# First-layernorm and V-projection phase: later token tiles transposed by DMA through a new staging buffer, input loads moved to the GpSimd queue, and the projection schedule interleaved

A Trainium2 kernel in raw Bass for eight cores, reviewed for correctness before it was run.

## The reference

~~~python
import numpy as np
import jax
import jax.numpy as jnp
def _softmax(x, axis=-1):
    return jax.nn.softmax(x, axis=axis)
def _gelu(x):
    return jax.nn.gelu(x, approximate=True)
def _silu(x):
    return jax.nn.silu(x)
def _sigmoid(x):
    return jax.nn.sigmoid(x)
def _layernorm(x, axis=-1, eps=1e-5):
    m = jnp.mean(x, axis=axis, keepdims=True)
    v = jnp.var(x, axis=axis, keepdims=True)
    return (x - m) / jnp.sqrt(v + eps)
def _scatter_add(tgt, idx, src, axis=0):
    return tgt.at[idx].add(src)
def _segment_sum(src, seg, n):
    return jax.ops.segment_sum(src, seg, n)
kernel_name = 'mk_sandwich_d1_jaxref_2048_1ad3da'
def setup_inputs(seed: int = 0):
    np.random.seed(seed)
    _w = jnp.asarray
    def _L0_attn_setup():
        import jax, jax.numpy as jnp
        import numpy as np
        HIDDEN_DIM = 2048
        NUM_HEADS = 16
        HEAD_DIM = HIDDEN_DIM // NUM_HEADS
        key = jax.random.key(seed)
        ks = jax.random.split(key, 5)
        B, S, D = (1, 2048, HIDDEN_DIM)
        scale = 1.0 / np.sqrt(D)
        return {'x': jax.random.normal(ks[0], (B, S, D), dtype=jnp.float32), 'w_q': jax.random.normal(ks[1], (D, D), dtype=jnp.float32) * scale, 'w_k': jax.random.normal(ks[2], (D, D), dtype=jnp.float32) * scale, 'w_v': jax.random.normal(ks[3], (D, D), dtype=jnp.float32) * scale, 'w_o': jax.random.normal(ks[4], (D, D), dtype=jnp.float32) * scale}
    _L0_attn_in = _L0_attn_setup()
    def _L0_ffn_setup():
        import jax, jax.numpy as jnp
        import numpy as np
        DIM_IN = 2048
        DIM_HIDDEN = 8192
        key = jax.random.key(seed)
        k_x, k_g, k_u, k_d = jax.random.split(key, 4)
        s_in = 1.0 / np.sqrt(DIM_IN)
        s_hid = 1.0 / np.sqrt(DIM_HIDDEN)
        x = jax.random.normal(k_x, (4, 2048, DIM_IN), dtype=jnp.float32)
        w_gate = jax.random.uniform(k_g, (DIM_HIDDEN, DIM_IN), jnp.float32, -s_in, s_in)
        w_up = jax.random.uniform(k_u, (DIM_HIDDEN, DIM_IN), jnp.float32, -s_in, s_in)
        w_down = jax.random.uniform(k_d, (DIM_IN, DIM_HIDDEN), jnp.float32, -s_hid, s_hid)
        return {'x': x, 'w_gate': w_gate, 'w_up': w_up, 'w_down': w_down}
    _L0_ffn_in = _L0_ffn_setup()
    _d = {
        "L0_attn_x": _L0_attn_in["x"],
        "L0_attn_w_q": _L0_attn_in["w_q"],
        "L0_attn_w_k": _L0_attn_in["w_k"],
        "L0_attn_w_v": _L0_attn_in["w_v"],
        "L0_attn_w_o": _L0_attn_in["w_o"],
        "L0_ffn_w_gate": _L0_ffn_in["w_gate"],
        "L0_ffn_w_up": _L0_ffn_in["w_up"],
        "L0_ffn_w_down": _L0_ffn_in["w_down"],
    }
    _x0 = _d["L0_attn_x"]
    _d["L0_attn_x"] = jax.random.normal(jax.random.fold_in(jax.random.key(seed), 1), (4, 2048, 2048), dtype=_x0.dtype)
    del _x0
    return _d
def reference(L0_attn_x, L0_attn_w_q, L0_attn_w_k, L0_attn_w_v, L0_attn_w_o, L0_ffn_w_gate, L0_ffn_w_up, L0_ffn_w_down):
    def _L0_attn_ref(x, w_q, w_k, w_v, w_o):
        import jax, jax.numpy as jnp
        import numpy as np
        HIDDEN_DIM = 2048
        NUM_HEADS = 16
        HEAD_DIM = HIDDEN_DIM // NUM_HEADS
        B, S, D = x.shape
        H, Hd = (NUM_HEADS, HEAD_DIM)
        q = (x @ w_q.T).reshape(B, S, H, Hd)
        k = (x @ w_k.T).reshape(B, S, H, Hd)
        v = (x @ w_v.T).reshape(B, S, H, Hd)
        scale = 1.0 / np.sqrt(Hd).astype(np.float32)
        scores = jnp.einsum('bqhd,bkhd->bhqk', q, k) * scale
        p = jax.nn.softmax(scores, axis=-1)
        o = jnp.einsum('bhqk,bkhd->bqhd', p, v).reshape(B, S, D)
        return o @ w_o.T
    def _L0_ffn_ref(x, w_gate, w_up, w_down):
        import jax, jax.numpy as jnp
        import numpy as np
        DIM_IN = 2048
        DIM_HIDDEN = 8192
        gate = jnp.einsum('bsd,hd->bsh', x, w_gate)
        up = jnp.einsum('bsd,hd->bsh', x, w_up)
        gated = jax.nn.silu(gate) * up
        return jnp.einsum('bsh,dh->bsd', gated, w_down)
    x = L0_attn_x
    x = x + _layernorm(_L0_attn_ref(_layernorm(x, axis=-1), L0_attn_w_q, L0_attn_w_k, L0_attn_w_v, L0_attn_w_o), axis=-1)
    x = x + _layernorm(_L0_ffn_ref(_layernorm(x, axis=-1), L0_ffn_w_gate, L0_ffn_w_up, L0_ffn_w_down), axis=-1)
    return x
~~~

## The kernel before

This version passed the check below.

~~~python
import contextlib
import numpy as np
import concourse.bass as bass
import concourse.mybir as mybir
from concourse.bass_utils import run_bass_kernel_spmd
F32 = mybir.dt.float32
BF16 = mybir.dt.bfloat16
U8 = mybir.dt.uint8
AF = mybir.ActivationFunctionType
ALU = mybir.AluOpType
D = 2048
S = 2048
NQ = 1024
H = 16
NKC = 16
NTC = 16
NQC = 8
NHC = 64
EPS = 1e-5
QK = float(np.float32(1.0) / np.float32(np.sqrt(128.0)))
SH = 3.0
LN1T_O = 0
VT_O = 65536
OT_O = 131072
W_O = 163840
R_O = W_O + 12288
C_O = R_O + 34816
class Ctr:
    __slots__ = ("s", "n")
    def __init__(self, s):
        self.s = s
        self.n = 0
class Buf:
    __slots__ = ("h", "wid")
    def __init__(self, h, wid):
        self.h = h
        self.wid = wid
    def __call__(self, off, *dims):
        return bass.AP(self.h, off, [[self.wid, 128]] + [list(d) for d in dims])
    def r(self, off, n):
        return bass.AP(self.h, off, [[self.wid, 128], [1, n]])
def build_nc():
    nc = bass.Bass("TRN2", target_bir_lowering=False)
    xb = nc.dram_tensor("xb", [S, D], F32, kind="ExternalInput").ap()
    wq = nc.dram_tensor("wq", [H, 128, D], F32, kind="ExternalInput").ap()
    wk = nc.dram_tensor("wk", [H, 128, D], F32, kind="ExternalInput").ap()
    wv = nc.dram_tensor("wv", [4, 4, 128, D], F32, kind="ExternalInput").ap()
    wo = nc.dram_tensor("wo", [NKC, 128, D], F32, kind="ExternalInput").ap()
    wg = nc.dram_tensor("wg", [NHC, 128, D], F32, kind="ExternalInput").ap()
    wu = nc.dram_tensor("wu", [NHC, 128, D], F32, kind="ExternalInput").ap()
    wd = nc.dram_tensor("wd", [4, 16, 128, D], F32, kind="ExternalInput").ap()
    idn = nc.dram_tensor("idn", [128, 128], F32, kind="ExternalInput").ap()
    x2s = nc.dram_tensor("x2s", [NQ, D], F32).ap()
    out = nc.dram_tensor("out", [NQ, D], F32, kind="ExternalOutput").ap()
    es = contextlib.ExitStack()
    def at(name, off, wid, dt):
        with contextlib.ExitStack() as st:
            if off:
                st.enter_context(nc.sbuf_tensor("pad_" + name, [128, off], U8))
            h = st.enter_context(nc.sbuf_tensor(name, [128, wid], dt))
        return Buf(h, wid)
    PS = Buf(es.enter_context(nc.psum_tensor("ps", [128, 4096], F32)), 4096)
    LN1T = at("ln1t", LN1T_O, 32768, BF16)
    VT = at("vt", VT_O, 32768, BF16)
    OT = at("ot", OT_O, 16384, BF16)
    XS = [at("xs%d" % i, o, 2048, F32) for i, o in enumerate(
        (OT_O, OT_O + 8192, OT_O + 16384, VT_O + 49152, VT_O + 57344))]
    XN = at("xn", OT_O + 24576, 4096, BF16)
    W = at("w", W_O, 6144, BF16)
    WV = at("wvs", R_O, 16384, BF16)
    KT = at("kt", R_O, 4096, BF16)
    QT = at("qt", R_O + 8192, 2048, BF16)
    PT = at("pt", R_O + 12288, 5120, BF16)
    TA = at("ta", R_O + 22528, 1024, BF16)
    TB = at("tb", R_O + 24576, 1024, BF16)
    RB = at("rb", R_O + 26624, 1024, BF16)
    REC = at("rec", R_O + 28672, 512, F32)
    RECL = at("recl", LN1T_O + 61440, 512, F32)
    PVC = at("pvc", R_O + 30720, 1024, F32)
    TC0 = at("tc0", OT_O + 30720, 1024, BF16)
    IDENT = at("ident", C_O, 128, BF16)
    ONES = at("ones", C_O + 256, 128, BF16)
    ST = at("st", C_O + 512, 48, F32)
    MV = at("mv", C_O + 704, 8, F32)
    SDV = at("sdv", C_O + 736, 8, F32)
    FS = at("fs", C_O + 768, 192, F32)
    KON = at("kon", C_O + 1536, 3, F32)
    WO = [at("wo0", VT_O, 8192, BF16), at("wo1", VT_O + 16384, 8192, BF16),
          at("wo2", VT_O + 32768, 8192, BF16)]
    WOL = [at("wo12", W_O + 8192, 2048, BF16), at("wo13", W_O, 2048, BF16),
           at("wo14", LN1T_O + 12288, 2048, BF16), at("wo15", W_O + 4096, 2048, BF16)]
    XR = at("xr", LN1T_O + 16384, 6144, F32)
    XN3 = at("xn3", LN1T_O + 40960, 6144, BF16)
    TT = at("tt", LN1T_O + 53248, 2048, F32)
    LN3T = at("ln3t", R_O, 16384, BF16)
    WE = [at("we%d" % i, W_O + 4096 * i, 2048, BF16) for i in range(3)]
    WE += [at("we%d" % (3 + i), OT_O + 4096 * i, 2048, BF16) for i in range(3)]
    WX = [at("wx%d" % i, o, 2048, BF16) for i, o in enumerate(
        [LN1T_O + 4096 * i for i in range(3)] + [VT_O + 49152 + 4096 * i for i in range(4)])]
    SIL = at("sil", OT_O + 12288, 2048, F32)
    RING = at("ring", OT_O, 16384, BF16)
    GA = at("ga", VT_O, 32768, BF16)
    GB = at("gb", LN1T_O, 32768, BF16)
    FO = at("fo", R_O, 12288, BF16)
    X2 = [at("x2_0", R_O + 24576, 2048, F32), at("x2_1", W_O, 2048, F32)]
    X2 += [at("x2_%d" % (2 + i), VT_O + 8192 * i, 2048, F32) for i in range(6)]
    def G(hc, off, n):
        return GA.r(1024 * hc + off, n) if hc < 32 else GB.r(1024 * (hc - 32) + off, n)
    def C(name):
        return Ctr(es.enter_context(nc.semaphore(name)))
    ops = {"t": [], "v": [], "s": [], "g": [], "y": []}
    past = {}
    def op(e, f, ctr=None, k=1):
        if ctr is None:
            ops[e].append(f)
            return None
        ctr.n += k
        ops[e].append(lambda eng, f=f, s=ctr.s, k=k: f(eng).then_inc(s, k))
        return ctr, ctr.n
    def wt(e, *toks):
        for tok in toks:
            if tok is None:
                continue
            c, v = tok
            if past.get((e, c), 0) >= v:
                continue
            past[(e, c)] = v
            ops[e].append(lambda eng, s=c.s, v=v: eng.wait_ge(s, v))
    def dma(e, dst, src, ctr):
        return op(e, lambda eng: eng.dma_start(dst, src), ctr, 16)
    def mm(dst, lhsT, rhs, start, stop, ctr=None):
        return op("t", lambda e: e.matmul(dst, lhsT, rhs, start=start, stop=stop), ctr)
    def act(dst, src, fn, ctr, bias=0.0, scale=1.0):
        return op("s", lambda e: e.activation(dst, src, fn, bias=bias, scale=scale), ctr)
    def copy_s(dst, src, ctr):
        return op("s", lambda e: e.activation(dst, src, AF.Copy), ctr)
    def tadd(dst, a, b, ctr):
        def f(e):
            with nc.allow_low_precision("bf16 softmax denominator tree"):
                return e.tensor_tensor(dst, a, b, ALU.add)
        return op("v", f, ctr)
    dI = C("dI")
    vK = C("vK")
    k_ident = dma("g", IDENT.r(0, 128), idn[:, :], dI)
    op("v", lambda e: e.memset(ONES.r(0, 128), 1.0))
    op("v", lambda e: e.memset(KON.r(0, 1), EPS))
    k_const = op("v", lambda e: e.memset(KON.r(1, 1), -SH), vK)
    wt("s", k_const)
    EPSC = KON.r(0, 1)
    op("s", lambda e: e.activation(KON.r(2, 1), EPSC, AF.Sqrt))
    NEGSH = KON.r(1, 1)
    dX = [C("dX%d" % i) for i in range(5)]
    dWV = [[C("dWV%d%d" % (i, c)) for c in range(4)] for i in range(2)]
    dW = [C("dW%d" % i) for i in range(3)]
    vB = C("vB")
    vM = C("vM")
    sSD = C("sSD")
    vRS = C("vRS")
    vXN = C("vXN")
    tT = C("tT")
    sT = C("sT")
    tV = C("tV")
    sV = C("sV")
    tG = C("tG")
    x_in, aggr, xnorm, xt_pe, lnt = {}, {}, {}, {}, {}
    bank_free = {b: None for b in range(8)}
    def x_load(tc):
        if tc >= 5:
            wt("y", xnorm[tc - 5])
        x_in[tc] = dma("y", XS[tc % 5].r(0, 2048), xb[tc * 128:(tc + 1) * 128, :], dX[tc % 5])
    def row_aggr(p):
        wt("v", (vB, vB.n))
        return op("v", lambda e: e.bn_aggr(MV.r(p * 2, 2), ST.r(p * 24, 24)), vM)
    def row_rstd(p, tok):
        wt("s", tok)
        sd = act(SDV.r(p * 2, 1), MV.r(p * 2 + 1, 1), AF.Sqrt, sSD, bias=EPSC)
        wt("v", sd)
        rs = op("v", lambda e: e.reciprocal(SDV.r(p * 2 + 1, 1), SDV.r(p * 2, 1)), vRS)
        wt("v", rs)
        return rs
    def x_stats(tc):
        p, xs = tc % 2, XS[tc % 5]
        wt("v", x_in[tc], aggr.get(tc - 2))
        for c in range(4):
            op("v", lambda e, c=c: e.bn_stats(ST.r(p * 24 + c * 6, 6), xs.r(c * 512, 512)), vB)
        aggr[tc] = row_aggr(p)
    def x_norm(tc):
        p, xs = tc % 2, XS[tc % 5]
        row_rstd(p, aggr[tc])
        if tc >= 2:
            wt("v", xt_pe[tc - 2])
        xnorm[tc] = op("v", lambda e: e.tensor_scalar(
            XN.r(p * 2048, 2048), xs.r(0, 2048), MV.r(p * 2, 1), SDV.r(p * 2 + 1, 1),
            ALU.subtract, ALU.mult), vXN)
    def x_transpose(tc):
        if tc == 0:
            wt("t", k_ident)
        wt("t", xnorm[tc])
        for q in range(4):
            wt("t", bank_free[q])
            for i in range(4):
                kc = 4 * q + i
                tok = mm(PS.r(q * 512 + i * 128, 128), XN.r((tc % 2) * 2048 + kc * 128, 128),
                         IDENT.r(0, 128), True, True, tT if i == 3 else None)
            wt("s", tok)
            bank_free[q] = copy_s(LN1T(4 * q * 2048 + tc * 128, (2048, 4), (1, 128)),
                                  PS(q * 512, (128, 4), (1, 128)), sT)
        xt_pe[tc] = tok
        lnt[tc] = bank_free[3]
    wv_in = {}
    def wv_load(g, after=(None, None, None, None)):
        for c in range(4):
            if g >= 2:
                wt("g", v_pe[(NTC - 1, g - 2)])
            wt("g", after[c])
            wv_in[(g, c)] = dma("g", WV.r((g % 2) * 8192 + c * 2048, 2048), wv[g, c, :, :], dWV[g % 2][c])
    v_pe = {}
    v_sb = {}
    v_bank = {}
    def v_part(tc, g, c):
        if c == 0:
            v_bank[(tc, g)] = 4 + len(v_bank) % 4
            wt("t", lnt[tc], bank_free[v_bank[(tc, g)]])
        b = v_bank[(tc, g)]
        wt("t", wv_in[(g, c)])
        for kc in range(4 * c, 4 * c + 4):
            tok = mm(PS.r(b * 512, 512), LN1T.r(kc * 2048 + tc * 128, 128),
                     WV.r((g % 2) * 8192 + kc * 512, 512), kc == 0, kc == NKC - 1,
                     tV if kc == NKC - 1 else None)
        if c == 3:
            v_pe[(tc, g)] = tok
    def v_out(tc, g):
        b = v_bank[(tc, g)]
        wt("s", v_pe[(tc, g)])
        bank_free[b] = v_sb[g] = copy_s(VT.r(g * 8192 + tc * 512, 512), PS.r(b * 512, 512), sV)
    def v_proj(tc, g):
        for c in range(4):
            v_part(tc, g, c)
        v_out(tc, g)
    w_in = {}
    w_done = {}
    def w_load(m):
        wt("g", w_done.get(m - 3))
        src = wq if m % 2 == 0 else wk
        w_in[m] = dma("g", W.r((m % 3) * 2048, 2048), src[m // 2, :, :], dW[m % 3])
    def x_norm_behind(tc):
        if tc < NTC:
            x_stats(tc)
        x_norm(tc - 1)
        if tc + 4 < NTC:
            x_load(tc + 4)
    for tc in range(5):
        x_load(tc)
    wv_load(0, [x_in[tc] for tc in range(4)])
    def x_at_once(tc):
        x_stats(tc)
        x_norm(tc)
        x_load(tc + 5)
    for tc in range(4):
        x_at_once(tc)
        x_transpose(tc)
        if tc:
            for t in range(tc):
                v_part(t, 0, tc - 1)
            for c in range(tc):
                v_part(tc, 0, c)
    x_at_once(4)
    x_transpose(4)
    x_at_once(5)
    for t in range(4):
        v_part(t, 0, 3)
        v_out(t, 0)
    for k in range(4, NTC):
        if k == 4:
            x_at_once(6)
            x_stats(7)
        elif k + 3 <= NTC:
            x_norm_behind(k + 3)
        if k + 1 < NTC:
            x_transpose(k + 1)
        v_proj(k, 0)
    wv_load(1, [x_in[tc] for tc in (7, 9, 11, 13)])
    wt("g", x_in[NTC - 1])
    for m in range(3):
        w_load(m)
    for g in (1, 2, 3):
        if g >= 2:
            wv_load(g)
        for tc in range(NTC):
            v_proj(tc, g)
    sG = C("sG")
    tS = C("tS")
    sE = C("sE")
    tPV = C("tPV")
    sPV = C("sPV")
    vT = C("vT")
    vR = C("vR")
    tD = C("tD")
    vRec = C("vRec")
    vO = C("vO")
    tO = C("tO")
    dWO = [C("dWO%d" % i) for i in range(7)]
    k_sb, q_sb = {}, {}
    rot = [0]
    def next_bank():
        rot[0] += 1
        return 6 + (rot[0] - 1) % 2
    def proj_group(h, gi):
        b = next_bank()
        m = 2 * h if gi < 2 else 2 * h + 1
        t0 = 512 * gi if gi < 2 else 512 * (gi - 2)
        for kc in range(NKC):
            if kc == 0:
                wt("t", bank_free[b], w_in[m])
            last = kc == NKC - 1
            tok = mm(PS.r(b * 512, 512), W.r((m % 3) * 2048 + kc * 128, 128),
                     LN1T.r(kc * 2048 + t0, 512), kc == 0, last, tG if last else None)
            if last:
                w_done[m] = tok
                wt("s", tok)
                if gi < 2:
                    dst = QT.r((h % 2) * 1024 + t0, 512)
                else:
                    dst = KT.r((h % 2) * 2048 + t0, 512)
                bank_free[b] = copy_s(dst, PS.r(b * 512, 512), sG)
                if gi < 2:
                    q_sb[(h, gi)] = bank_free[b]
                else:
                    k_sb[(h, gi - 2)] = bank_free[b]
            yield
    exp_tok, pv_tok, tree_tok, sum_tok, pvc_tok, o_tok = {}, {}, {}, {}, {}, {}
    def scores(h, i):
        pr = i % 2
        if i == 0:
            wt("t", q_sb[(h, 0)], q_sb[(h, 1)])
            wt("t", bank_free[0], bank_free[1])
        if i == 1:
            wt("t", bank_free[2], bank_free[3])
        if i % 4 == 0:
            wt("t", k_sb[(h, i // 4)])
        n = 16 * h + i
        if n >= 2:
            wt("t", exp_tok[n - 2])
        for hf in range(2):
            tok = mm(PS.r(pr * 1024 + hf * 512, 512), KT.r((h % 2) * 2048 + i * 128, 128),
                     QT.r((h % 2) * 1024 + hf * 512, 512), True, True, tS if hf else None)
        wt("s", tok)
        if n >= 5:
            wt("s", pv_tok[n - 5], tree_tok[(n - 5) // 2])
        exp_tok[n] = act(PT.r((n % 5) * 1024, 1024), PS.r(pr * 1024, 1024), AF.Exp, sE,
                         bias=NEGSH, scale=QK)
        bank_free[2 * pr] = bank_free[2 * pr + 1] = exp_tok[n]
    def pv(h, i):
        n = 16 * h + i
        if i == 0:
            wt("t", v_sb[h // 4], bank_free[4], bank_free[5])
        wt("t", exp_tok[n])
        for hf in range(2):
            tok = mm(PS.r((4 + hf) * 512, 512), VT.r((h // 4) * 8192 + i * 512 + (h % 4) * 128, 128),
                     PT.r((n % 5) * 1024 + hf * 512, 512), i == 0, i == 15, tPV if hf else None)
        pv_tok[n] = tok
        if i == 15:
            wt("s", tok)
            if h >= 1:
                wt("s", o_tok[(h - 1, 1)])
            pvc_tok[h] = copy_s(PVC.r(0, 1024), PS.r(2048, 1024), sPV)
            bank_free[4] = bank_free[5] = pvc_tok[h]
    def tree(h, i):
        n = 16 * h + i
        r = i // 4
        dst = TA if i % 4 == 1 else TB
        wt("v", exp_tok[n], (vT, vT.n), (vR, vR.n))
        tree_tok[n // 2] = tadd(dst.r(0, 1024), PT.r(((n - 1) % 5) * 1024, 1024),
                                PT.r((n % 5) * 1024, 1024), vT)
        if i % 4 != 3:
            return
        wt("v", tree_tok[n // 2])
        part = tadd((TC0 if r == 0 else TA).r(0, 1024), TA.r(0, 1024), TB.r(0, 1024), vT)
        if r == 0:
            return
        wt("v", part)
        if r == 1 and h >= 1:
            wt("v", den_tok[(h - 1, 1)])
        sum_tok[h] = tadd(RB.r(0, 1024), (TC0 if r == 1 else RB).r(0, 1024), TA.r(0, 1024), vR)
    den_tok = {}
    def denominators(h, hf, b):
        wt("t", sum_tok[h], bank_free[b])
        rc = RECL if (h, hf) == (H - 1, 1) else REC
        den_tok[(h, hf)] = tok = mm(PS.r(b * 512, 512), ONES.r(0, 128), RB.r(hf * 512, 512), True, True, tD)
        wt("v", tok, (vO, vO.n))
        bank_free[b] = rec = op("v", lambda e: e.reciprocal(rc.r(0, 512), PS.r(b * 512, 512)), vRec)
        wt("v", rec, pvc_tok[h])
        o_tok[(h, hf)] = op("v", lambda e: e.tensor_tensor(
            OT.r(h * 1024 + hf * 512, 512), PVC.r(hf * 512, 512), rc.r(0, 512), ALU.mult), vO)
    wo_in = {}
    def wo_load(c, tok):
        wt("g", tok)
        wo_in[c] = dma("g", WO[c](0, (2048, 4), (1, 2048)),
                       bass.AP(wo.tensor, c * 4 * 128 * D, [[D, 128], [128 * D, 4], [1, D]]), dWO[c])
    def wo_last(kc, tok):
        wt("g", tok)
        wo_in[kc] = dma("g", WOL[kc - 12].r(0, 2048), wo[kc, :, :], dWO[kc - 9])
    def wo_at(kc, j):
        return WO[kc // 4].r((kc % 4) * 2048 + j * 512, 512) if kc < 12 else WOL[kc - 12].r(j * 512, 512)
    o_pe = {}
    def o_bank(n):
        return [6, 7, 2, 3, 4, 5, 0, 1][n % 8]
    def oproj(n, kc):
        qc, j = n // 4, n % 4
        b = o_bank(n)
        if kc == 0:
            wt("t", bank_free[b])
        wt("t", wo_in[kc // 4 if kc < 12 else kc], o_tok[(kc, 0 if qc < 4 else 1)])
        tok = mm(PS.r(b * 512, 512), OT.r(kc * 1024 + qc * 128, 128),
                 wo_at(kc, j), kc == 0, kc == NKC - 1,
                 tO if kc == NKC - 1 else None)
        if kc == NKC - 1:
            o_pe[n] = tok
    for gi in range(4):
        for _ in proj_group(0, gi):
            pass
    w_load(3)
    def fill_of(h):
        for hh, gi in ((h, 4), (h, 5), (h + 1, 0), (h + 1, 1), (h + 1, 2), (h + 1, 3)):
            if hh == H:
                break
            yield from proj_group(hh, gi)
            if gi == 5 and h + 2 < H:
                w_load(2 * h + 4)
            if gi == 1 and h + 2 < H:
                w_load(2 * h + 5)
            if gi == 5 and h == H - 2:
                wo_last(12, w_done[2 * h + 1])
            if gi == 1 and h == H - 2:
                wo_last(13, w_done[2 * h + 2])
            if gi == 5 and h == H - 1:
                wo_last(14, w_done[2 * h + 1])
                wo_last(15, w_done[2 * h + 1])
        if h == H - 1:
            for n in (0, 1):
                for kc in range(14):
                    oproj(n, kc)
                    yield
    FILL = [6, 5, 5, 6, 5, 5, 8, 8, 6, 5, 5, 6, 5, 5, 8, 8]
    LASTFILL = [6, 5, 5, 6, 5, 5, 3, 3, 3, 3, 3, 3, 3, 3, 2, 2]
    for h in range(H):
        fills = FILL if h < H - 1 else LASTFILL
        fill = fill_of(h)
        for i in range(16):
            scores(h, i)
            if h >= 1 and i in (3, 6):
                denominators(h - 1, 0 if i == 3 else 1, next_bank())
            for _ in range(fills[i]):
                next(fill, None)
            if i >= 2:
                pv(h, i - 2)
            elif h >= 1:
                pv(h - 1, 14 + i)
            if i % 2:
                tree(h, i)
            if i == 1 and h in (4, 8, 12):
                wo_load(h // 4 - 1, pv_tok[16 * h - 1])
        next(fill, None)
    oproj(0, 14)
    pv(H - 1, 14)
    oproj(1, 14)
    pv(H - 1, 15)
    op("s", lambda e: e.activation(KON.r(2, 1), EPSC, AF.Sqrt))
    for kc in range(15):
        oproj(2, kc)
    denominators(H - 1, 0, 0)
    for n in (3, 4):
        for kc in range(15):
            oproj(n, kc)
    dXR = [C("dXR%d" % i) for i in range(3)]
    dXS = [C("dXS%d" % i) for i in range(3)]
    vP = C("vP")
    sTT = C("sTT")
    vAd = C("vAd")
    vN3 = C("vN3")
    dT3 = [C("dT3%d" % i) for i in range(NQC)]
    dWE = [C("dWE%d" % i) for i in range(13)]
    xr_in, x2_st, n3_tok, t3_in, add_tok = {}, {}, {}, {}, {}
    def xr_load(qc):
        sl = qc % 3
        if qc >= 3:
            wt("y", x2_st[qc - 3], n3_tok[qc - 3])
        else:
            wt("y", w_done[2 * H - 1])
        xr_in[qc] = dma("y", XR.r(sl * 2048, 2048), xb[qc * 128:(qc + 1) * 128, :], dXR[sl])
    def o_stats(n):
        b = o_bank(n)
        wt("v", o_pe[n])
        op("v", lambda e: e.bn_stats(ST.r((n % 4) * 6, 6), PS.r(b * 512, 512)), vB)
    def o_chain(qc):
        sl, p = qc % 3, qc % 2
        rs = row_rstd(0, row_aggr(0))
        nm = op("v", lambda e: e.tensor_scalar(MV.r(4, 1), MV.r(0, 1), SDV.r(1, 1), -1.0, ALU.mult, ALU.mult), vP)
        wt("s", nm)
        tt = {}
        for j in range(4):
            n = 4 * qc + j
            wt("s", add_tok.get((qc - 1, j)))
            b = o_bank(n)
            tt[j] = act(TT.r(j * 512, 512), PS.r(b * 512, 512), AF.Identity, sTT,
                          bias=MV.r(4, 1), scale=SDV.r(1, 1))
            bank_free[b] = tt[j]
        wt("v", xr_in[qc])
        def add(j):
            wt("v", tt[j])
            o = sl * 2048 + j * 512
            add_tok[(qc, j)] = op("v", lambda e: e.tensor_tensor(
                XR.r(o, 512), XR.r(o, 512), TT.r(j * 512, 512), ALU.add), vAd)
        def stats(j):
            wt("v", add_tok[(qc, j)])
            op("v", lambda e: e.bn_stats(ST.r(24 + j * 6, 6), XR.r(sl * 2048 + j * 512, 512)), vB)
        add(0)
        add(1)
        stats(0)
        add(2)
        stats(1)
        add(3)
        stats(2)
        stats(3)
        wt("y", add_tok[(qc, 3)])
        x2_st[qc] = dma("y", x2s[qc * 128:(qc + 1) * 128, :], XR.r(sl * 2048, 2048), dXS[sl])
    def o_norm(qc):
        sl = qc % 3
        row_rstd(1, row_aggr(1))
        if qc >= 3:
            wt("v", t3_in[qc - 3])
        n3_tok[qc] = op("v", lambda e: e.tensor_scalar(
            XN3.r(sl * 2048, 2048), XR.r(sl * 2048, 2048), MV.r(2, 1), SDV.r(3, 1),
            ALU.subtract, ALU.mult), vN3)
        if qc + 3 < NQC:
            xr_load(qc + 3)
    def t3(qc):
        wt("s", n3_tok[qc])
        t3_in[qc] = op("s", lambda e: e.dma_start(
            LN3T(qc * 128, (1024, NKC), (1, 128)), XN3.r((qc % 3) * 2048, 2048), transpose=True), dT3[qc], 16)
    we_in, we_done = {}, {}
    def we_buf(m):
        return WX[m] if m < 7 else WE[m % 6]
    def we_load(m, tok=None):
        wt("g", tok, we_done.get(m - 6) if m >= 13 else None)
        src = wg if m % 2 == 0 else wu
        we_in[m] = dma("g", we_buf(m).r(0, 2048), src[m // 2, :, :], dWE[m if m < 7 else 7 + m % 6])
    for qc in range(3):
        xr_load(qc)
    for m in range(3):
        we_load(m, w_done[2 * H - 1])
    for n in range(5):
        oproj(n, 15)
        o_stats(n)
        if n == 3:
            o_chain(0)
    for n in range(5, 4 * NQC):
        qc, j = n // 4, n % 4
        for kc in range(NKC):
            oproj(n, kc)
        o_stats(n)
        if j == 1:
            o_norm(qc - 1)
        if n == 11:
            denominators(H - 1, 1, 1)
        if n in (11, 15, 19, 23):
            we_load(n // 4 + 1, o_pe[n])
        if j == 2:
            t3(qc - 1)
        if j == 3:
            o_chain(qc)
    o_norm(NQC - 1)
    t3(NQC - 1)
    wt("g", o_pe[4 * NQC - 1], t3_in[NQC - 1])
    for m in range(7, 13):
        we_load(m)
    tE = C("tE")
    sS = C("sS")
    vG = C("vG")
    e_n = [0]
    sil_free = {}
    e_pe = [None]
    def eproj(hc, kind, hf, banks):
        m = 2 * hc + kind
        b = banks[e_n[0] % len(banks)]
        e_n[0] += 1
        wt("t", we_in[m], bank_free[b])
        for qc in range(4 * hf, 4 * hf + 4):
            wt("t", t3_in[qc])
        for kc in range(NKC):
            last = kc == NKC - 1
            tok = mm(PS.r(b * 512, 512), we_buf(m).r(kc * 128, 128),
                     LN3T.r(kc * 1024 + hf * 512, 512), kc == 0, last, tE if last else None)
        we_done[m] = e_pe[0] = tok
        return b, tok
    def gate_out(hc, hf, gb):
        sl = (2 * hc + hf) % 4
        wt("s", gb[1], sil_free.get(sl))
        bank_free[gb[0]] = sil = act(SIL.r(sl * 512, 512), PS.r(gb[0] * 512, 512), AF.Silu, sS)
        return sil
    def up_out(hc, hf, sil, ub):
        sl = (2 * hc + hf) % 4
        wt("v", ub[1], sil)
        bank_free[ub[0]] = sil_free[sl] = op("v", lambda e: e.tensor_tensor(
            G(hc, hf * 512, 512), SIL.r(sl * 512, 512), PS.r(ub[0] * 512, 512), ALU.mult), vG)
        return sil_free[sl]
    B8 = [6, 7, 2, 3, 4, 5, 0, 1]
    sil3 = []
    for hf in range(2):
        for hc in range(3):
            gb = eproj(hc, 0, hf, B8)
            ub = eproj(hc, 1, hf, B8)
            up_out(hc, hf, gate_out(hc, hf, gb), ub)
        sil3.append(gate_out(3, hf, eproj(3, 0, hf, B8)))
    for hf in range(2):
        up_out(3, hf, sil3[hf], eproj(3, 1, hf, B8))
    for m in range(13, 14):
        we_load(m)
    for hc in range(4, NHC):
        if hc == 32:
            for qc in range(NQC):
                wt("v", x2_st[qc])
        gbs = [eproj(hc, 0, hf, B8) for hf in range(2)]
        ubs = [eproj(hc, 1, hf, B8) for hf in range(2)]
        for hf in range(2):
            g_tok = up_out(hc, hf, gate_out(hc, hf, gbs[hf]), ubs[hf])
        for m in (2 * hc + 6, 2 * hc + 7):
            if m < 2 * NHC:
                we_load(m)
    dRG = [C("dRG%d" % i) for i in range(8)]
    dX2s = [C("dY%d" % i) for i in range(NQC)]
    dO = [C("dO%d" % i) for i in range(NQC)]
    tF = C("tF")
    tFq = C("tFq")
    sF = C("sF")
    vF = C("vF")
    sX = C("sX")
    vY = C("vY")
    SLOT = [5, 6, 7, 0, 1, 2, 3, 4]
    ring_in, ring_done = {}, {}
    def ring_load(n):
        if n < 3:
            wt("g", o_pe[4 * NQC - 1])
        elif n < 8:
            wt("g", e_pe[0], g_tok)
        else:
            wt("g", ring_done[n - 8])
        ring_in[n] = dma("g", RING.r(SLOT[n % 8] * 2048, 2048), wd[n // 16, n % 16, :, :], dRG[n % 8])
    def x2_load(qc, tok):
        wt("y", tok, x2_st[qc])
        return dma("y", X2[qc].r(0, 2048), x2s[qc * 128:(qc + 1) * 128, :], dX2s[qc])
    for n in range(8):
        ring_load(n)
    x2_in = {0: x2_load(0, e_pe[0]), 1: x2_load(1, e_pe[0])}
    def fmm(j, n, i, qc, ctr=None):
        hc = 4 * (n % 16) + i
        return mm(PS.r(qc * 512, 512), G(hc, qc * 128, 128), RING.r(SLOT[n % 8] * 2048 + i * 512, 512),
                  hc == 0, hc == NHC - 1, ctr)
    late = [b for pair in (gbs, ubs) for b, _ in pair]
    early = [b for b in range(8) if b not in late] + late
    for j in range(4):
        X = 2 if j < 3 else 7
        for q in range(16 - X):
            n = 16 * j + q
            wt("t", ring_in[n])
            for i in range(4):
                for qc in (early if j == q == i == 0 else range(NQC)):
                    if q == 0 and i == 0:
                        wt("t", bank_free[qc])
                    tok = fmm(j, n, i, qc, tFq if (i == 3 and qc == NQC - 1) else None)
            ring_done[n] = tok
            if n + 8 < 64:
                ring_load(n + 8)
            if j == 3 and q == 8:
                wt("y", ring_in[63])
                for qc in range(2, NQC):
                    x2_in[qc] = x2_load(qc, ring_done[16 * j + 5])
        if j == 0:
            wt("t", g_tok)
        for q in range(16 - X, 16):
            wt("t", ring_in[16 * j + q])
        for qc in range(NQC):
            for q in range(16 - X, 16):
                n = 16 * j + q
                for i in range(4):
                    end = q == 15 and i == 3
                    tok = fmm(j, n, i, qc, tF if end else (tFq if qc == NQC - 1 and i == 3 else None))
                if qc == NQC - 1:
                    ring_done[n] = tok
            done = tok
            wt("v", done)
            st = op("v", lambda e, qc=qc, j=j: e.bn_stats(FS.r(qc * 24 + j * 6, 6), PS.r(qc * 512, 512)), vB)
            if j < 3:
                wt("s", st)
                bank_free[qc] = copy_s(FO.r(qc * 1536 + j * 512, 512), PS.r(qc * 512, 512), sF)
                continue
            p = qc % 2
            wt("v", st)
            ag = op("v", lambda e, qc=qc, p=p: e.bn_aggr(MV.r(p * 2, 2), FS.r(qc * 24, 24)), vM)
            row_rstd(p, ag)
            nm = op("v", lambda e, p=p: e.tensor_scalar(
                MV.r(4 + p, 1), MV.r(p * 2, 1), SDV.r(p * 2 + 1, 1), -1.0, ALU.mult, ALU.mult), vP)
            wt("s", nm, x2_in[qc])
            hi = act(X2[qc].r(1024, 1024), X2[qc].r(1024, 1024), AF.Identity, sX, bias=MV.r(4 + p, 1))
            wt("v", (sF, sF.n), x2_in[qc])
            def scaled(o, w, src, p=p, qc=qc):
                return op("v", lambda e: e.scalar_tensor_tensor(
                    X2[qc].r(o, w), src, SDV.r(p * 2 + 1, 1), X2[qc].r(o, w), ALU.mult, ALU.add), vY)
            lo = scaled(0, 1024, FO.r(qc * 1536, 1024))
            wt("s", lo)
            lo = act(X2[qc].r(0, 1024), X2[qc].r(0, 1024), AF.Identity, sX, bias=MV.r(4 + p, 1))
            wt("v", hi)
            scaled(1024, 512, FO.r(qc * 1536 + 1024, 512))
            hi = scaled(1536, 512, PS.r(qc * 512, 512))
            for o, tok in ((0, lo), (1024, hi)):
                wt("y", tok)
                dma("y", out[qc * 128:(qc + 1) * 128, o:o + 1024], X2[qc].r(o, 1024), dO[qc])
        if j < 3:
            for n in (16 * j + 14, 16 * j + 15):
                ring_load(n + 8)
    for qc in range(NQC):
        wt("y", (dO[qc], 32))
    with nc.Block() as block:
        @block.tensor
        def _(eng):
            for f in ops["t"]:
                f(eng)
        @block.vector
        def _(eng):
            for f in ops["v"]:
                f(eng)
        @block.scalar
        def _(eng):
            for f in ops["s"]:
                f(eng)
        @block.gpsimd
        def _(eng):
            for f in ops["g"]:
                f(eng)
        @block.sync
        def _(eng):
            for f in ops["y"]:
                f(eng)
    es.close()
    return nc
_NC_CACHE = [None]
def _layouts(w_q, w_k, w_v, w_o, w_gate, w_up, w_down):
    def rows(wm, n):
        return np.ascontiguousarray(wm.reshape(n, 128, NKC, 128).transpose(0, 3, 2, 1)).reshape(n, 128, D)
    wv_t = np.ascontiguousarray(
        w_v.reshape(4, 512, 4, 4, 128).transpose(0, 2, 4, 3, 1)).reshape(4, 4, 128, D)
    wo_t = np.ascontiguousarray(w_o.reshape(D, NKC, 128).transpose(1, 2, 0))
    wd_t = np.ascontiguousarray(
        w_down.reshape(4, 512, 16, 4, 128).transpose(0, 2, 4, 3, 1)).reshape(4, 16, 128, D)
    return rows(w_q, H), rows(w_k, H), wv_t, wo_t, rows(w_gate, NHC), rows(w_up, NHC), wd_t
def kernel(L0_attn_x, L0_attn_w_q, L0_attn_w_k, L0_attn_w_v, L0_attn_w_o,
           L0_ffn_w_gate, L0_ffn_w_up, L0_ffn_w_down):
    x = np.asarray(L0_attn_x, dtype=np.float32)
    wq_t, wk_t, wv_t, wo_t, wg_t, wu_t, wd_t = _layouts(
        np.asarray(L0_attn_w_q, np.float32), np.asarray(L0_attn_w_k, np.float32),
        np.asarray(L0_attn_w_v, np.float32), np.asarray(L0_attn_w_o, np.float32),
        np.asarray(L0_ffn_w_gate, np.float32), np.asarray(L0_ffn_w_up, np.float32),
        np.asarray(L0_ffn_w_down, np.float32))
    if _NC_CACHE[0] is None:
        _NC_CACHE[0] = build_nc()
    nc = _NC_CACHE[0]
    shared = {"wq": wq_t, "wk": wk_t, "wv": wv_t, "wo": wo_t, "wg": wg_t, "wu": wu_t, "wd": wd_t,
              "idn": np.eye(128, dtype=np.float32)}
    in_maps = []
    for core in range(8):
        b, half = core // 2, core % 2
        own = x[b, half * NQ:(half + 1) * NQ, :]
        oth = x[b, (1 - half) * NQ:(2 - half) * NQ, :]
        m = dict(shared)
        m["xb"] = np.ascontiguousarray(np.concatenate([own, oth], axis=0))
        in_maps.append(m)
    res = run_bass_kernel_spmd(nc, in_maps, core_ids=list(range(8)))
    full = np.empty((4, S, D), np.float32)
    for core in range(8):
        b, half = core // 2, core % 2
        full[b, half * NQ:(half + 1) * NQ, :] = res.results[core]["out"]
    return full
~~~

## The change

The change takes ten of the sixteen layernorm transposes off TensorE and ScalarE. Token tiles 6 to 15 are normalised into a four-slot staging buffer, `XNB`, and a transposing DMA on the sync queue writes them straight into `LN1T`. Input tiles and V weights now share the GpSimd queue in the order in which they are needed, and the first `bn_stats` block of the next tile fills the vector engine's wait for the square root. V groups 0 and 1 are interleaved, so TensorE has matmuls to run while later tiles are still being normalised.

~~~diff
--- before.py
+++ after.py
@@ -65,8 +65,9 @@
     OT = at("ot", OT_O, 16384, BF16)
     XS = [at("xs%d" % i, o, 2048, F32) for i, o in enumerate(
         (OT_O, OT_O + 8192, OT_O + 16384, VT_O + 49152, VT_O + 57344))]
     XN = at("xn", OT_O + 24576, 4096, BF16)
+    XNB = at("xnb", VT_O + 32768, 8192, BF16)
     W = at("w", W_O, 6144, BF16)
     WV = at("wvs", R_O, 16384, BF16)
     KT = at("kt", R_O, 4096, BF16)
     QT = at("qt", R_O + 8192, 2048, BF16)
@@ -140,9 +141,8 @@
                 return e.tensor_tensor(dst, a, b, ALU.add)
         return op("v", f, ctr)
     dI = C("dI")
     vK = C("vK")
-    k_ident = dma("g", IDENT.r(0, 128), idn[:, :], dI)
     op("v", lambda e: e.memset(ONES.r(0, 128), 1.0))
     op("v", lambda e: e.memset(KON.r(0, 1), EPS))
     k_const = op("v", lambda e: e.memset(KON.r(1, 1), -SH), vK)
     wt("s", k_const)
@@ -156,8 +156,9 @@
     vM = C("vM")
     sSD = C("sSD")
     vRS = C("vRS")
     vXN = C("vXN")
+    dLT = [C("dLT%d" % i) for i in range(4)]
     tT = C("tT")
     sT = C("sT")
     tV = C("tV")
     sV = C("sV")
@@ -165,10 +166,10 @@
     x_in, aggr, xnorm, xt_pe, lnt = {}, {}, {}, {}, {}
     bank_free = {b: None for b in range(8)}
     def x_load(tc):
         if tc >= 5:
-            wt("y", xnorm[tc - 5])
-        x_in[tc] = dma("y", XS[tc % 5].r(0, 2048), xb[tc * 128:(tc + 1) * 128, :], dX[tc % 5])
+            wt("g", xnorm[tc - 5])
+        x_in[tc] = dma("g", XS[tc % 5].r(0, 2048), xb[tc * 128:(tc + 1) * 128, :], dX[tc % 5])
     def row_aggr(p):
         wt("v", (vB, vB.n))
         return op("v", lambda e: e.bn_aggr(MV.r(p * 2, 2), ST.r(p * 24, 24)), vM)
     def row_rstd(p, tok):
@@ -177,22 +178,34 @@
         wt("v", sd)
         rs = op("v", lambda e: e.reciprocal(SDV.r(p * 2 + 1, 1), SDV.r(p * 2, 1)), vRS)
         wt("v", rs)
         return rs
-    def x_stats(tc):
+    def x_stats(tc, blocks):
         p, xs = tc % 2, XS[tc % 5]
         wt("v", x_in[tc], aggr.get(tc - 2))
-        for c in range(4):
+        for c in blocks:
             op("v", lambda e, c=c: e.bn_stats(ST.r(p * 24 + c * 6, 6), xs.r(c * 512, 512)), vB)
-        aggr[tc] = row_aggr(p)
     def x_norm(tc):
         p, xs = tc % 2, XS[tc % 5]
+        x_stats(tc, range(1 if tc >= 7 else 0, 4))
+        aggr[tc] = row_aggr(p)
+        if 6 <= tc < NTC - 1:
+            x_stats(tc + 1, range(1))
         row_rstd(p, aggr[tc])
-        if tc >= 2:
-            wt("v", xt_pe[tc - 2])
+        if tc >= 6:
+            dst = XNB.r((tc - 6) % 4 * 2048, 2048)
+            wt("v", lnt.get(tc - 4) if tc >= 10 else None)
+        else:
+            dst = XN.r(p * 2048, 2048)
+            wt("v", xt_pe.get(tc - 2))
         xnorm[tc] = op("v", lambda e: e.tensor_scalar(
-            XN.r(p * 2048, 2048), xs.r(0, 2048), MV.r(p * 2, 1), SDV.r(p * 2 + 1, 1),
+            dst, xs.r(0, 2048), MV.r(p * 2, 1), SDV.r(p * 2 + 1, 1),
             ALU.subtract, ALU.mult), vXN)
+    def x_transpose_dma(tc):
+        wt("y", xnorm[tc])
+        lnt[tc] = op("y", lambda e: e.dma_start(
+            LN1T(tc * 128, (2048, NKC), (1, 128)), XNB.r((tc - 6) % 4 * 2048, 2048), transpose=True),
+            dLT[tc % 4], 16)
     def x_transpose(tc):
         if tc == 0:
             wt("t", k_ident)
         wt("t", xnorm[tc])
@@ -207,13 +220,12 @@
                                   PS(q * 512, (128, 4), (1, 128)), sT)
         xt_pe[tc] = tok
         lnt[tc] = bank_free[3]
     wv_in = {}
-    def wv_load(g, after=(None, None, None, None)):
-        for c in range(4):
+    def wv_load(g, chunks=range(4)):
+        for c in chunks:
             if g >= 2:
                 wt("g", v_pe[(NTC - 1, g - 2)])
-            wt("g", after[c])
             wv_in[(g, c)] = dma("g", WV.r((g % 2) * 8192 + c * 2048, 2048), wv[g, c, :, :], dWV[g % 2][c])
     v_pe = {}
     v_sb = {}
     v_bank = {}
@@ -242,52 +254,83 @@
     def w_load(m):
         wt("g", w_done.get(m - 3))
         src = wq if m % 2 == 0 else wk
         w_in[m] = dma("g", W.r((m % 3) * 2048, 2048), src[m // 2, :, :], dW[m % 3])
-    def x_norm_behind(tc):
+    x_load(0)
+    k_ident = dma("g", IDENT.r(0, 128), idn[:, :], dI)
+    for c in range(4):
+        x_load(c + 1)
+        wv_load(0, [c])
+    def x_next(tc):
         if tc < NTC:
-            x_stats(tc)
-        x_norm(tc - 1)
-        if tc + 4 < NTC:
-            x_load(tc + 4)
-    for tc in range(5):
-        x_load(tc)
-    wv_load(0, [x_in[tc] for tc in range(4)])
-    def x_at_once(tc):
-        x_stats(tc)
-        x_norm(tc)
-        x_load(tc + 5)
-    for tc in range(4):
-        x_at_once(tc)
+            x_norm(tc)
+            if tc + 5 < NTC:
+                x_load(tc + 5)
+    x_next(0)
+    x_transpose(0)
+    x_next(1)
+    v_part(0, 0, 0)
+    x_transpose(1)
+    x_next(2)
+    v_part(1, 0, 0)
+    for tc in (2, 3):
+        for t in range(tc - 1):
+            v_part(t, 0, tc - 1)
         x_transpose(tc)
-        if tc:
-            for t in range(tc):
-                v_part(t, 0, tc - 1)
-            for c in range(tc):
-                v_part(tc, 0, c)
-    x_at_once(4)
-    x_transpose(4)
-    x_at_once(5)
-    for t in range(4):
+        x_next(tc + 1)
+        v_part(tc - 1, 0, tc - 1)
+        for c in range(tc):
+            v_part(tc, 0, c)
+    for t in range(2):
         v_part(t, 0, 3)
         v_out(t, 0)
-    for k in range(4, NTC):
-        if k == 4:
-            x_at_once(6)
-            x_stats(7)
-        elif k + 3 <= NTC:
-            x_norm_behind(k + 3)
-        if k + 1 < NTC:
-            x_transpose(k + 1)
+    x_transpose(4)
+    x_next(5)
+    for t in range(2, 4):
+        v_part(t, 0, 3)
+        v_out(t, 0)
+    v_part(4, 0, 0)
+    v_part(4, 0, 1)
+    v_part(4, 0, 2)
+    x_transpose(5)
+    wv_load(1, [0])
+    x_next(6)
+    x_transpose_dma(6)
+    v_part(4, 0, 3)
+    v_out(4, 0)
+    wv_load(1, [1, 2, 3])
+    for tc in range(7, 10):
+        x_next(tc)
+        x_transpose_dma(tc)
+        if tc == 7:
+            v_proj(5, 0)
+        else:
+            for t in range(4):
+                v_part(t, 1, tc - 8)
+    for c in (2, 3):
+        for t in range(4):
+            v_part(t, 1, c)
+            if c == 3:
+                v_out(t, 1)
+    for k in range(6, NTC):
+        if k + 4 < NTC:
+            x_next(k + 4)
+            x_transpose_dma(k + 4)
         v_proj(k, 0)
-    wv_load(1, [x_in[tc] for tc in (7, 9, 11, 13)])
-    wt("g", x_in[NTC - 1])
+        v_proj(k - 2, 1)
     for m in range(3):
         w_load(m)
-    for g in (1, 2, 3):
-        if g >= 2:
-            wv_load(g)
-        for tc in range(NTC):
+    for k in (NTC - 2, NTC - 1):
+        v_proj(k, 1)
+    for g in (2, 3):
+        wv_load(g)
+        if g == 2:
+            for c in range(4):
+                for t in range(2):
+                    v_part(t, g, c)
+            v_out(0, g)
+            v_out(1, g)
+        for tc in range(2 if g == 2 else 0, NTC):
             v_proj(tc, g)
     sG = C("sG")
     tS = C("tS")
     sE = C("sE")
~~~

## The check

The check is the build for the chip, then a run in the instruction-level simulator with its race detector on. The run must end, and the outputs must be finite and agree with the reference within bounds. The ways it can end:

A. it passes
B. a data race: two accesses to the same memory (SBUF, PSUM or DRAM) that nothing orders, a PSUM bank conflict among them
C. a semaphore race: a wait that different increments can meet, or an increment or clear that is not ordered with a wait and can change what the wait sees
D. deadlock or hang: instructions wait on each other for ever, whether the build finds the cycle, the simulator stops, or the run times out
E. NaN or inf turns up in an output or on the way
F. wrong values: finite, but they differ from the reference by more than the check allows
G. a read of memory that was never written or still holds another tile's data, or an access out of bounds
H. the build refuses the kernel: no space, an operand or instruction that the hardware rules do not allow, or a check of the builder such as low-precision accumulation
I. the chip stops the program with an error

## The review, before the run

**`XNB` placement.** `XNB` covers VT_O+32768 to VT_O+49152, which is exactly the group 2 part of `VT`. `XS[3]` starts at VT_O+49152, so they only touch. Groups 0 and 1 end at VT_O+32768, so their `v_out` copies miss it. The first group 2 write is `v_out(0, 2)`, and ScalarE waits there on `v_pe[(0, 2)]`. TensorE reaches that after `v_proj(15, 0)`, having waited on `lnt[6]` to `lnt[15]` in turn. Every transposing DMA has therefore read its slot. The same chain covers `XS[3]` and `XS[4]` under group 3.

**`XNB` reuse.** The slot is `(tc - 6) % 4`, so tile 10 reuses tile 6's. `wt("v", lnt.get(tc - 4) if tc >= 10 else None)` waits for that DMA to complete. `.get` could hide a missing token, but `x_transpose_dma(6)` to `(9)` are built before `x_next(10)`, and later tiles keep that distance.

**`dLT` counts.** Tiles 6, 10 and 14 use `dLT[2]` with values 16, 32 and 48; 7, 11 and 15 use `dLT[3]`; 8 and 12 use `dLT[0]`; 9 and 13 use `dLT[1]`. Transpose 10 waits on `xnorm[10]`, which waited on `lnt[6]`, so two DMAs never fill one count together. TensorE may test for 16 while transpose 10 is adding, but 16 was already reached by transpose 6 alone.

**Transpose form.** The destination `LN1T(tc * 128, (2048, NKC), (1, 128))` has the same form as `t3`, with row step 2048 in place of 1024. It fills the columns that the old `copy_s` filled. Dtype is bf16, 128 partitions, offsets are multiples of 256 bytes, and the queue is HWDGE. The later transposes on the scalar queue are ordered behind these through TensorE and the vector engine, so two transpose streams never overlap.

**Statistics.** `x_norm(6)` to `x_norm(14)` issue block 0 of the next tile, and tiles 7 to 15 then issue `range(1, 4)`; every tile gets four blocks. The early block waits on `aggr[tc - 1]`, the last reader of that `ST` half. `row_aggr` waits on the full `vB` count. `MV` and `SDV` keep the two-tile alternation of the old `x_at_once`.

**`XN` and `XS`.** Tiles 2 to 5 wait on `xt_pe[tc-2]`, which is set by then in each case. `x_load(tc)` waits on `xnorm[tc-5]` on the GpSimd queue, and the lookahead block for tile tc+1 was loaded at `x_next(tc-4)`.

**PSUM.** Banks are 4 + (`len(v_bank)` mod 4), counting the tiles opened so far. Group 0 tiles 0 to 5 take 4, 5, 6, 7, 4, 5. The four open group 1 tiles take 6, 7, 4, 5, freed by `v_out` of tiles 2, 3, 4 and 5. Tile (6,0) takes 6 after `v_out(0, 1)`. Open accumulations never share a bank. Chunks 0 to 3 of each early tile appear once and in order.

**`WV`.** Group 0 ends with tile 15 and group 1 ends with tile 15, so `v_pe[(NTC - 1, g - 2)]` still marks the last reader of each half. `v_sb[g]` is also set last by tile 15.

**Deadlock.** The GpSimd queue starts with ten loads that wait on nothing, including all of V group 0. `x_load(5)` then waits on `xnorm[0]`. Group 1 chunk 0 sits behind `xnorm[5]` and chunks 1 to 3 behind `xnorm[6]`; neither needs group 1. ScalarE's square root for tile 10 follows `v_out(3, 1)`, which needs tiles 0 to 5 and those chunks. `x_norm(10)` waits on a sync-queue DMA that depends on `xnorm[6]`. No cycle found.

**Rest.** Four more semaphores give about 114. `w_load(0)` to `w_load(2)` write `W`, untouched until then. The transpose moves bf16 values exactly, so the numerics hold.

The place deserving least trust is `XNB` lying over live `VT` space, with its order resting on transitive waits through TensorE.

A 92%, B 3%, C 1%, D 1%, E 0.5%, F 1%, G 0.5%, H 0.5%, I 0.5%
Forecast: A

## The result

The version passed the check. It also gave the right result on a Trainium2 chip.

## Which parts matter

Each of these was run through the same check:

- the change without its part at lines 144 to 144 (from `k_ident = dma("g", IDENT.r(0, 128), idn[:, :], dI)`) of the kernel before: failed with a data race ("RaceCondition: Single-core race (core 0) / WRITE(ident) without proper synchronization with prior op WRITE(ident) that updates dI to 16, but this WRITE only waited on dI >= 0. Both are SDMA packets (numbered per (queue, engine) ring, over the whole run, in the order their producers registered them): prior is packets on SWDGE queue 0 (qPoolDynamic) engines 0,1,2,3,4,5,6,7,8,9,10,11,12,13,14,15 (#0 on engine 0); current is packets on SWDGE queue 0 (qPoolDynamic) engines 0,1,2,3,4,5,6,7,8,9,10,11,12,13,14,15 (#2 on engine 0): same ring (engine 0), but no pa")

## Why

**Evidence.** The whole change passed the build and the race-checked simulator, and gave the right result on a Trainium2 chip. Only one part was taken out and run, the deletion of the early identity load. The other slips below come from reading and were not run.

**Identity load.** The change deletes the early `k_ident = dma("g", IDENT.r(0, 128), idn[:, :], dI)` and issues the same line after `x_load(0)`. With the deletion left out, two DMAs write `IDENT` and both add to `dI`. The run failed with "this WRITE only waited on dI >= 0", on one ring, prior "#0" and current "#2". The code places `x_load(0)`, now on the same queue, between them. Queue order alone did not count as order. Both copies load the same `idn`, so the run shows a race and not a wrong value.

**`XNB` reuse.** Tile 10 takes the slot of tile 6, since `(tc - 6) % 4` is 0 for both. VectorE first waits on `lnt.get(tc - 4)`, the completion of the DMA that read the slot. Had it waited on `xnorm[tc - 4]`, the new tile could overwrite a slot that the DMA was still reading. The `.get` is safe because `x_transpose_dma(6)` to `x_transpose_dma(9)` are all built before `x_next(10)`, and those of tiles 10 and 11 before `x_next(14)`.

**`XNB` over `VT`.** `XNB` covers the bytes of V group 2. The first group 2 copy, `v_out(0, 2)`, waits on `v_pe[(0, 2)]`. TensorE reaches that after the `for k in range(6, NTC)` loop, where each `v_proj(k, 0)` waits on `lnt[k]`, so every DMA read has ended. Starting group 2 before TensorE had made all of those waits could break this.

**Shared `dLT` semaphores.** `dLT[2]` serves tiles 6, 10 and 14 with targets 16, 32 and 48. Transpose 10 waits on `xnorm[10]`, which waited on `lnt[6]`, so increments of two transposes never mix below a target. The slot period and the semaphore period are both four, which keeps this true.

**PSUM banks.** `bank_free` is read when the code is built, so `v_out` of a bank's earlier tile must stand above the next tile's first `v_part`. Tiles (0,0) to (5,0) take banks 4, 5, 6, 7, 4, 5. `v_out(0, 0)` stands above `v_part(4, 0, 0)`, and `v_proj(5, 0)` follows `v_out(1, 0)`. The four open group 1 tiles take 6, 7, 4, 5, each after its earlier `v_out`. Moving `v_part(4, 0, 0)` above `v_out(0, 0)` would leave its bank wait without that token.

**Statistics.** `x_norm(6)` to `x_norm(14)` issue block 0 of tiles 7 to 15, and those tiles then run `range(1, 4)`. Every tile gets four blocks. `row_aggr` waits on the whole `vB` count, the early block included. Had the early block started one tile later, with `tc >= 7` unchanged, tile 7 would miss block 0 and aggregate the stale one of tile 5.

**No cycle.** The GpSimd queue opens with ten loads that wait on nothing. Later input loads wait on `xnorm` of tiles whose inputs stand earlier on that queue, so the waiter follows its holder in code order.

**Not settled.** No timing is shown, so the gain from interleaving is unknown.

## On a chip

This version gave the right result on a Trainium2 chip. What a simulator pass alone would leave open is the transposes: the Trainium skill's "DMA: Bandwidth & Descriptors" page says that two transposing streams in flight together can silently corrupt both outputs, and nothing shown says whether the simulator models that. The code keeps the sync-queue transposes and the later scalar-queue `t3` apart through TensorE and VectorE waits.

## The review in hindsight

The forecast of a pass was right. The deciding steps were the byte ranges that put `XNB` exactly over V group 2, followed by the chain from `v_out(0, 2)` through `v_pe[(0, 2)]` back to `lnt[6]` to `lnt[15]`. Pairing each slot reuse with the semaphore period of four settled the counts.

One point goes unsaid. The review counts the identity load only among the "ten loads that wait on nothing" and does not mention that the old line was deleted when the new one was added. The one run with a part left out shows that this deletion was needed: with both lines present the check reports a race on `ident`. The diff shows the deletion, so the conclusion stands.

## What to carry to other kernels

When a DMA is moved to another place in the program, check that the old issue is gone: two loads into the same bytes with no wait between them are a write-write race even with equal data and on one queue, as the run above shows. When an earlier DMA writes the bytes that a later DMA reads or writes, take their order from a wait on the full completion count and not from the queue, as the Trainium skill's DMA page also advises. When a staging buffer is laid over memory used later, trace every engine's first later write back to the completion of every DMA that reads the buffer.
